# A change to a kernel

A Trainium2 kernel in raw Bass. Each change is traced through the code before it is run; then its result is given, and at the end why.

## The inputs

From the reference program:

~~~python
kernel_name = 'mk_metaformer_d2_conv_nhwc256_r4_bad007'
~~~

The reference program's inputs, by name, type and shape:

~~~text
x: float32 [32, 16, 16, 64]
L0_conv_W_in: float32 [64, 168]
L0_conv_dt_bias: float32 [8]
L0_conv_A_log: float32 [8]
L0_conv_D_param: float32 [8]
L0_conv_ln_gamma: float32 [128]
L0_conv_ln_beta: float32 [128]
L0_conv_W_out: float32 [128, 64]
L0_ffn_gate_w: float32 [64, 8]
L0_ffn_gate_b: float32 [8]
L0_ffn_W1: float32 [8, 64, 128]
L0_ffn_b1: float32 [8, 128]
L0_ffn_W2: float32 [8, 128, 64]
L0_ffn_b2: float32 [8, 64]
L1_conv_gamma_k: float32 [1, 1, 8, 64]
L1_conv_gamma_s: float32 [3, 3, 64, 1]
L1_conv_beta: float32 [64]
L1_conv_beta_outside: float32 [64]
L1_conv_gamma_outside: float32 [64]
L1_ffn_Wg: float32 [64, 8]
L1_ffn_bg: float32 [8]
L1_ffn_W1: float32 [8, 64, 256]
L1_ffn_b1: float32 [8, 256]
L1_ffn_W2: float32 [8, 256, 64]
L1_ffn_b2: float32 [8, 64]
~~~

## The kernel

This version passes the check below. Parts that the changes do not touch are left out, as marked.

~~~python
from contextlib import ExitStack
import numpy as np
import concourse.bass as bass
from concourse import mybir
F32 = mybir.dt.float32
F16 = mybir.dt.float16
ACT = mybir.ActivationFunctionType
ALU = mybir.AluOpType
AX = mybir.AxisListType.X
P = 128
IMAGES, SIDE, C = 32, 16, 64
PIX = SIDE * SIDE
IPG = 4
GROUPS = IMAGES // IPG
TOK = IPG * PIX
T = TOK // P
HALF = TOK // 2
E = 8
PAIRS = E // 2
INNER, STATE, HEADS = 128, 16, 8
HDIM = INNER // HEADS
PROJ = INNER + 2 * STATE + HEADS
CHUNKS = (1, 2)
RING = 8
EXP_LN = "natural_log_exp_and_others"
WS = 16.0
class Count:
    def __init__(self, sem, per):
        self.sem, self.per = sem, per
    def at(self, g, k=None):
        return g * self.per + (self.per if k is None else k)
SLOTS = E * sum(CHUNKS)
LAG = 4
NO_FINAL = (-1, -1, -1, -1)
PE_AT = dict(
    ab=dict(turn_a=13, proj0=17, proj1=19, proj2=20, c_cols=21, state=23, y0=24, y1=26, y_sums=28,
            mix_out=29, turn_b=32, gate=35, send=36),
    cd=dict(turn_c=4, pool0=4, turn_u=11, turn_d=15, gate=16, send=19),
    final=(12, 14, 24, 26))
ACT_AT = dict(
    ab=dict(sums_a=5, turn_a=13, proj0=17, proj1=18, proj2=19, c_cols=21, decay=21, y0=24, y1=26,
            sums_b=30, turn_b=31, top2=35, send=36),
    cd=dict(sums_c=1, turn_c=4, norms=9, sums_d=11, turn_d=14, top2=17, send=18),
    final=NO_FINAL)
DVE_AT = dict(
    ab=dict(centre_a=0, sums_a=7, norm_a=10, decay=21, values=22, state=23, y_sums=28, mix_out=29,
            centre_b=29, sums_b=30, norm_b=31, top2=35, weights=35),
    cd=dict(centre_c=1, sums_c=1, norm_c=3, pool0=5, pool1=6, pool2=7, pool3=7, turn_u=10, centre_d=10,
            sums_d=12, norm_d=14, top2=17, weights=18),
    final=(12, 13, 24, 27))
POOL_AT = dict(
    ab=dict(sums_a=7, norm_a=9, state=26, y_sums=28, sums_b=29),
    cd=dict(sums_c=1, norm_c=2, scale=8, sums_d=12),
    final=NO_FINAL)
SP_AT = dict(
    ab=dict(decay=22, send=35),
    cd=dict(send=21),
    final=NO_FINAL)
STORE_AT = 36
AB_LEAD = 36
def moe_start(layer, g):
    return SLOTS * (g - 1) if layer == 0 else SLOTS * g + E
def ab_start(g):
    return moe_start(0, g) - AB_LEAD
def cd_start(g):
    return moe_start(0, g) + E * CHUNKS[0] + LAG + 2
def final_slots(layer, g, at):
    m = moe_start(layer, g)
    return m + at["final"][2 * layer], m + at["final"][2 * layer + 1]
def walk(moe, final, ab, cd, at, store=None):
    for slot in range(ab_start(0), moe_start(1, GROUPS - 1) + 2 * SLOTS):
        for g in range(GROUPS):
            for layer in range(2):
                s = slot - moe_start(layer, g)
                if 0 <= s < E * CHUNKS[layer] + LAG + 2:
                    moe((layer, g), s)
        for g in range(GROUPS):
            for layer in (1, 0):
                for half in range(2):
                    if slot == final_slots(layer, g, at)[half]:
                        final((layer, g), half)
            if store and slot == moe_start(1, g) + STORE_AT:
                store(g)
            for stage, start, table in ((ab, ab_start(g), at["ab"]), (cd, cd_start(g), at["cd"])):
                for step, s in table.items():
                    if slot == start + s:
                        stage(g, step)
LOADS = {"in": 4, "out": 4, "experts0": 9, "conv1": 7, "experts1": 7}
PREP = {"in": 3, "out": 10, "bias": 11, "experts0": 15, "experts1": 20}
def build_metaformer(nc, x, W_in, dt_bias, A_log, D_param, ln_gamma, ln_beta, W_out, g0_w, g0_b, m0_W1, m0_b1,
                     m0_W2, m0_b2, gamma_k, gamma_s, beta, beta_out, gamma_out, g1_w, g1_b, m1_W1, m1_b1, m1_W2,
                     m1_b2, out):
    ORDER = sorted(((l, g) for l in range(2) for g in range(GROUPS)), key=lambda m: moe_start(*m))
    POS = {m: n for n, m in enumerate(ORDER)}
    CHUNK_BASE = {}
    n = 0
    for m in ORDER:
        CHUNK_BASE[m] = n
        n += E * CHUNKS[m[0]]
    with ExitStack() as ctx:
        def sb(name, shape, dt=F32):
            return ctx.enter_context(nc.sbuf_tensor(name, shape, dt))
        def psum(name, shape, dt=F32):
            return ctx.enter_context(nc.psum_tensor(name, shape, dt))
        def sem(name):
            return ctx.enter_context(nc.semaphore(name))
        def count(name, per):
            return Count(sem(name), per)
        ident16 = sb("ident16", [P, P], F16)
        ident32 = sb("ident32", [P, P])
        fold = sb("fold", [P, C])
# ... lines 112 to 133 left out
        NC = [E * c for c in CHUNKS]
# ... lines 135 to 139 left out
        taps = sb("taps", [P, 9])
        nbias = sb("nbias", [P, 1])
        bo_rep = sb("bo_rep", [P, C])
        go_col = sb("go_col", [P, 1])
        X0 = [sb(f"X0_{i}", [P, T, C]) for i in range(2)]
        X0b = sb("X0b", [P, T, C])
        X1 = [sb(f"X1_{i}", [P, T, C]) for i in range(2)]
        X2 = [sb(f"X2_{i}", [P, T, C]) for i in range(2)]
        X2b = sb("X2b", [P, T, C])
        X3 = [sb(f"X3_{i}", [P, T, C]) for i in range(2)]
        X4 = [sb(f"X4_{i}", [P, T, C]) for i in range(2)]
        xcen = sb("xcen", [P, T, C])
        xsq = sb("xsq", [P, T, C])
        xnrm = xcen
        xcen2 = sb("xcen2", [P, T, C])
        xsq2 = sb("xsq2", [P, T, C])
        xnrm2 = sb("xnrm2", [P, T, C])
        xcen_b = sb("xcen_b", [P, T, C])
        xsq_b = sb("xsq_b", [P, T, C])
# ... lines 159 to 177 left out
        WB = [sb(f"WB{l}", [P, PAIRS, TOK]) for l in range(2)]
        H = sb("H", [P, RING, TOK])
        w1_f = H[:, 0:2, :].rearrange("p n h -> p (n h)")
        w1_f1 = H[:, 2:4, :].rearrange("p n h -> p (n h)")
        ACC = [sb(f"ACC{l}", [P, TOK]) for l in range(2)]
        YW = sb("YW", [P, 4, HALF])
        PAD = sb("PAD", [P, 2 * SIDE + 3, SIDE + 2])
# ... lines 185 to 187 left out
        scratch = [[nc.dram_tensor(f"w_scratch{l}_{i}", [E, TOK], F32).ap() for i in range(2)] for l in range(2)]
# ... lines 189 to 191 left out
        sC = psum("sC", [P, HALF])
# ... lines 193 to 224 left out
        x1s = count("x1s", 1)
        x1v = count("x1v", 1)
        gmm = [count(f"gmm{l}", 1) for l in range(2)]
        GV = 17
        gv = [count(f"gv{l}", GV) for l in range(2)]
        ge = [count(f"ge{l}", 1) for l in range(2)]
        wtr = [count(f"wtr{l}", 1) for l in range(2)]
        wts = [count(f"wts{l}", 1) for l in range(2)]
        w_out = [[sem(f"w_out{l}_{i}") for i in range(2)] for l in range(2)]
        w_in = [[sem(f"w_in{l}_{i}") for i in range(2)] for l in range(2)]
        x2b = count("x2b", 1)
        ctr = count("ctr", 1)
        sqT = count("sqT", 4)
        cmm = count("cmm", 1)
        tap = count("tap", 9)
        nact = count("nact", 2)
        nsc = count("nsc", 1)
        utr = count("utr", 1)
        cz = count("cz", 2)
# ... lines 244 to 246 left out
        scaled = sem("scaled")
        summed = sem("summed")
        ftr = sem("ftr")
        fin = sem("fin")
# ... lines 251 to 253 left out
        def ring_free(m, s):
            if s < RING:
                m = ORDER[POS[m] - 1]
                s += E * CHUNKS[m[0]]
            return 8 * POS[m] + 2 * ((s - RING) // (2 * CHUNKS[m[0]])) + 2
        def y_unit(m, s):
            n = s - LAG
            if not 0 <= n < E * CHUNKS[m[0]]:
                return None
            j, r = divmod(n, 2 * CHUNKS[m[0]])
            return (j, *divmod(r, CHUNKS[m[0]]))
        def sums_until(u):
            return 6 * (u // 8) + max(0, u % 8 - 1)
        A_USES = ("turn_a", "proj0", "proj1", "proj2", "c_cols", "state", "y0", "y1", "y_sums", "mix_out",
                  "turn_b", "gate", "send")
        C_USES = dict(turn_c="turn_c", pool="pool0", turn_u="turn_u", turn_d="turn_d", gate="gate", send="send")
        def previous(uses):
            uses = sorted(uses, key=lambda u: u[0])
            return {u[1:]: b[1:] for b, u in zip(uses, uses[1:])}
        BEFORE_A = previous((ab_start(g) + PE_AT["ab"][k], k, g) for g in range(GROUPS) for k in A_USES)
        BEFORE_C = previous([(cd_start(g) + PE_AT["cd"][at], k, g) for g in range(GROUPS) for k, at in C_USES.items()]
                            + [(final_slots(l, g, PE_AT)[h] - 0.5, ("fin", l, h), g) for g in range(GROUPS) for l in range(2)
                               for h in range(2)])
        def a_read(name, g):
            if (name, g) not in BEFORE_A:
                return zeroed, 1
            name, g = BEFORE_A[(name, g)]
            count, k = {"turn_a": (trS["a"], 1), "proj0": (pjS, 1), "proj1": (pjS, 2), "proj2": (pjS, 3),
                        "c_cols": (ctC, 1), "state": (kvC, 2), "y0": (yev, 2), "y1": (yev, 4), "y_sums": (yvar, 1),
                        "mix_out": (x1s, 1), "turn_b": (trS["b"], 1), "gate": (gv[0], 1),
                        "send": (wts[0], 1)}[name]
            return count.sem, count.at(g, k)
        def c_read(name, g):
            if (name, g) not in BEFORE_C:
                return zeroed, 1
            name, g = BEFORE_C[(name, g)]
            if name[0] == "fin":
                return fin, 2 * POS[(name[1], g)] + name[2] + 1
            count, k = {"turn_c": (sqT, 4), "pool": (tap, 2), "turn_u": (cz, 2), "turn_d": (trS["d"], 1),
                        "gate": (gv[1], 1), "send": (wts[1], 1)}[name]
            return count.sem, count.at(g, k)
        def grouped(dram, g):
            return dram[g].rearrange("m (p k) c -> p m (k c)", k=2)
        def tiled(ap):
            return ap[:, :, :].rearrange("p (m k) c -> p m (k c)", k=2)
        def image_rows(ap):
            return ap.rearrange("p (q r) c -> p q r c", q=2)[:, :, 0:SIDE, :]
        pixels = image_rows(PAD[:, 1:2 * SIDE + 3, 1:SIDE + 1])
        norms = image_rows(nacc[:, :, :])
        def per_tile(ap, width):
            return ap.unsqueeze(2).to_broadcast([P, T, width])
        def per_col(ap, n, width):
            return ap.unsqueeze(1).to_broadcast([P, n, width])
        LN = {
# ... lines 308 to 312 left out
        def parts(L):
            s = LN[L]["s"]
            return s[:, :, 0:C], s[:, :, C:2 * C]
# ... lines 316 to 318 left out
        def _(sp):
            def rep(ap):
                return ap.partition_broadcast(P)
            def both_halves(dst, src):
                return [(dst[half * C:half * C + C], src) for half in range(2)]
            def load(which, pairs):
                assert len(pairs) == LOADS[which]
                for dst, src in pairs:
                    sp.dma_start(dst, src).then_inc(loaded[which], 16)
            sp.dma_start(tiled(X0[0]), grouped(xd, 0)).then_inc(x_loaded[0], 16)
            load("in", both_halves(win_f, W_in) + [(dtb[:, :], rep(dt_bias)), (alog[:, :], rep(A_log))])
            load("out", [(wout_f[:, :], W_out), (gam_col[:, :], ln_gamma.rearrange("(c o) -> c o", o=1)),
# ... lines 331 to 337 left out
            load("conv1", both_halves(taps, gamma_s.rearrange("a b c o -> c (a b o)"))
                 + both_halves(nbias, beta.rearrange("(c o) -> c o", o=1))
                 + both_halves(go_col, gamma_out.rearrange("(c o) -> c o", o=1)) + [(bo_rep[:, :], rep(beta_out))])
            sp.wait_ge(zeroed, 2)
            gk = gamma_k.rearrange("a b i o -> (a b i) o")
            for half in range(2):
                for grp in range(8):
                    r = half * C + grp * 8
                    sp.dma_start(mix[r:r + 8, r:r + 8], gk[:, grp * 8:grp * 8 + 8]).then_inc(mix_loaded, 16)
            load("experts1", both_halves(gw_f[1], g1_w) + [(gb[1][:, :], rep(g1_b)),
                 (b1[1][:, :], m1_b1.rearrange("e (c h) -> h (e c)", h=P)),
                 (w2[1][:, :, :], m1_W2.rearrange("e (c h) f -> h (e c) f", h=P))] + [
                (b2[1][half * C:half * C + C, :], m1_b2.rearrange("(j a) f -> a f j", a=2)[half])
                for half in range(2)])
            for half in range(2):
                sp.dma_start(w1_f1[half * C:half * C + C, :].rearrange("d (e h) -> d e h", e=E),
                             m1_W1.rearrange("e d h -> d e h")).then_inc(w1_loaded, 16)
            def spread_weights(l, g):
                i = g % 2
                sp.wait_ge(wts[l].sem, wts[l].at(g))
                sp.dma_start(scratch[l][i].rearrange("e (t p) -> (e t) p", p=P), wTs[l][:, :]).then_inc(w_out[l][i], 16)
                sp.wait_ge(w_out[l][i], 16 * (g // 2 + 1))
                if g >= 1:
                    sp.wait_ge(scaled, 8 * (POS[(l, g - 1)] + 1))
                for a in range(2):
                    src = scratch[l][i].rearrange("(j a) n -> a j n", a=2)[a]
                    sp.dma_start(WB[l][a * C:a * C + C, :, :], src.partition_broadcast(C)).then_inc(w_in[l][i], 16)
            def ab(g, k):
                if k == "decay" and g + 1 < GROUPS:
                    if g >= 1:
                        sp.wait_ge(x0b.sem, x0b.at(g - 1))
                        sp.wait_ge(ln_v["a"].sem, ln_v["a"].at(g - 1, 2))
                    sp.dma_start(tiled(X0[(g + 1) % 2]), grouped(xd, g + 1)).then_inc(x_loaded[(g + 1) % 2], 16)
                if k == "send":
                    spread_weights(0, g)
            def cd(g, k):
                if k == "send":
                    spread_weights(1, g)
            def moe(m, s):
                pass
            def final(m, half):
                pass
            walk(moe, final, ab, cd, SP_AT)
            for i in range(2):
                sp.wait_ge(x_stored[i], 16 * (GROUPS // 2))
        @block.gpsimd
        def _(pool):
            pool.memset(ident16[:, :], 0.0).then_inc(ident_made, 1)
# ... lines 386 to 390 left out
            pool.wait_ge(ident_made, 4)
            pool.tensor_tensor(fold[:, :], ident32[:, 0:C], ident32[:, C:2 * C], ALU.add).then_inc(ident_made, 1)
            def variance(L, g):
                d, st = LN[L], stat[L]
                pool.wait_ge(ln_v[L].sem, ln_v[L].at(g, 3))
                if L == "a" and g == 0:
                    pool.wait_ge(zeroed, 5)
                pool.tensor_scalar(st[:, 2, :], st[:, 1, :], 1.0 / d["w"], d["eps"], ALU.mult, ALU.add)\
                    .then_inc(ln_p[L].sem, 1)
                pool.wait_ge(ln_p[L].sem, ln_p[L].at(g, 1))
                pool.tensor_tensor(st[:, 3, :], st[:, 2, :], neg_half[:, :], ALU.pow).then_inc(ln_p[L].sem, 1)
            def lo_part(L, g):
                hi, lo = parts(L)
                pool.wait_ge(ln_v[L].sem, ln_v[L].at(g, 5))
                pool.tensor_tensor(lo, LN[L]["n"][:, :, :], hi, ALU.subtract).then_inc(ln_lo[L].sem, 1)
            def ab(g, k):
                if k == "sums_a":
                    variance("a", g)
                elif k == "norm_a":
                    lo_part("a", g)
                elif k == "state":
                    if g == 0:
                        pool.wait_ge(prep, PREP["bias"])
                    if g >= 1:
                        pool.wait_ge(x1v.sem, x1v.at(g - 1))
                    pool.wait_ge(x_loaded[g % 2], 16 * (g // 2 + 1))
                    pool.tensor_tensor(X0b[:, :, :], X0[g % 2][:, :, :], per_col(out_bias[:, :], T, C), ALU.add)\
                        .then_inc(x0b.sem, 1)
                elif k == "y_sums":
                    pool.wait_ge(yvar.sem, yvar.at(g))
                    pool.tensor_tensor(stat["n"][:, 3, :], stat["n"][:, 2, :], neg_half[:, :], ALU.pow)\
                        .then_inc(yrs.sem, 1)
                elif k == "sums_b":
                    variance("b", g)
            def cd(g, k):
                if k == "sums_c":
                    variance("c", g)
                elif k == "norm_c":
                    if g >= 1:
                        pool.wait_ge(cz.sem, cz.at(g - 1))
                    pool.wait_ge(fin, 2 * (POS[(0, g)] + 1))
                    if g == 0:
                        pool.wait_ge(loaded["conv1"], 16 * LOADS["conv1"])
                    pool.tensor_tensor(X2b[:, :, :], X2[g % 2][:, :, :], per_col(bo_rep[:, :], T, C), ALU.add)\
                        .then_inc(x2b.sem, 1)
                elif k == "scale":
                    pool.wait_ge(nact.sem, nact.at(g, 2))
                    pool.tensor_tensor(zT[:, :, :].rearrange("p q (r c) -> p q r c", r=SIDE), norms,
                                       xg[:, :, :].rearrange("p q (r c) -> p q r c", r=SIDE), ALU.mult)\
                        .then_inc(nsc.sem, 1)
                elif k == "sums_d":
                    variance("d", g)
            def moe(m, s):
                unit = y_unit(m, s - 2)
                l = m[0]
                if unit and unit[0] >= 1 and unit[2] == CHUNKS[l] - 1:
                    j, hf, _ = unit
                    u = 8 * POS[m] + 2 * j + hf
                    cols = slice(hf * HALF, (hf + 1) * HALF)
                    pool.wait_ge(scaled, u + 1)
                    if j >= 2:
                        pool.wait_ge(summed, sums_until(u - 2))
                    pool.tensor_tensor(ACC[l][:, cols], ACC[l][:, cols], YW[:, u % 4, :], ALU.add).then_inc(summed, 1)
            def final(m, half):
                pass
            def store(g):
                pool.wait_ge(fin, 2 * (POS[(1, g)] + 1))
                pool.dma_start(grouped(od, g), tiled(X4[g % 2])).then_inc(x_stored[g % 2], 16)
            walk(moe, final, ab, cd, POOL_AT, store)
        @block.scalar
        def _(act):
            act.wait_ge(loaded["in"], 16 * LOADS["in"])
            nc.scalar.activation(expa[:, :], alog[:, :], ACT.Exp).then_inc(prep_act, 1)
            tables = [None]
            def exp_ln_tables():
                if tables[0] != EXP_LN:
                    act.preload_act_table_set(EXP_LN)
                    tables[0] = EXP_LN
            def squares(L, g):
                d = LN[L]
                act.wait_ge(ln_v[L].sem, ln_v[L].at(g, 2))
                nc.scalar.activation(d["q"][:, :, :], d["c"][:, :, :], ACT.Square).then_inc(ln_s[L].sem, 1)
            def evacuate_T(L, g, src, dst, k=None):
                act.wait_ge(tr[L].sem, tr[L].at(g, k))
                nc.scalar.activation(dst, src, ACT.Copy).then_inc(trS[L].sem, 1)
            def gate_exp(l, g):
                act.wait_ge(gv[l].sem, gv[l].at(g, 3))
                exp_ln_tables()
                nc.scalar.activation(gt[l][:, 2], gt[l][:, 1], ACT.Exp).then_inc(ge[l].sem, 1)
            def gate_evac(l, g, src):
                act.wait_ge(wtr[l].sem, wtr[l].at(g))
                if g >= 1:
                    act.wait_ge(w_out[l][(g - 1) % 2], 16 * ((g - 1) // 2 + 1))
                nc.scalar.activation(wTs[l][:, :], src[0:E * T, 0:P], ACT.Copy).then_inc(wts[l].sem, 1)
            def ab(g, k):
                if k == "sums_a":
                    squares("a", g)
                elif k == "turn_a":
                    evacuate_T("a", g, sA16, xTa[:, :])
                elif k in ("proj0", "proj1", "proj2"):
                    n = int(k[-1])
                    tiles = slice(3 * n, min(3 * n + 3, T))
                    cols = (tiles.stop - tiles.start) * PROJ
                    act.wait_ge(pj.sem, pj.at(g, n + 1))
                    nc.scalar.activation(proj[:, tiles, :].rearrange("p t n -> p (t n)"), sA[:, 0:cols], ACT.Copy,
                                         scale=1.0 / WS).then_inc(pjS.sem, 1)
                elif k == "c_cols":
                    act.wait_ge(ct.sem, ct.at(g))
                    nc.scalar.activation(ctS[:, :], sA[0:64, :], ACT.Copy).then_inc(ctC.sem, 1)
                elif k == "decay":
                    act.wait_ge(dtv.sem, dtv.at(g, 2))
                    exp_ln_tables()
                    nc.scalar.activation(zdt[:, 2], zdt[:, 1], ACT.Exp).then_inc(dts.sem, 1)
                    act.wait_ge(dts.sem, dts.at(g, 1))
                    nc.scalar.activation(zdt[:, 3], zdt[:, 2], ACT.Ln, bias=1.0).then_inc(dts.sem, 1)
                elif k in ("y0", "y1"):
                    hf = int(k[-1])
                    cols = slice(hf * HALF, (hf + 1) * HALF)
                    act.wait_ge(ymm.sem, ymm.at(g, hf + 1))
                    nc.scalar.activation(ysq[:, cols], sA[:, :], ACT.Square, scale=1.0 / WS).then_inc(yev.sem, 1)
                    nc.scalar.activation(yT[:, cols], sA[:, :], ACT.Copy, scale=1.0 / WS).then_inc(yev.sem, 1)
                elif k == "sums_b":
                    squares("b", g)
                elif k == "turn_b":
                    if g >= 2:
                        act.wait_ge(h_ready, CHUNK_BASE[(0, g - 2)] + E)
                    evacuate_T("b", g, sA16, xT[0][g % 2][:, :])
                elif k == "top2":
                    gate_exp(0, g)
                elif k == "send":
                    gate_evac(0, g, sA)
            def cd(g, k):
                if k == "sums_c":
                    squares("c", g)
                elif k == "turn_c":
                    act.wait_ge(ctr.sem, ctr.at(g))
                    if g == 0:
                        act.wait_ge(zeroed, 2)
                        act.wait_ge(loaded["conv1"], 16 * LOADS["conv1"])
                    for q in range(2):
                        nc.scalar.activation(
                            pixels[:, q].rearrange("p r (c k) -> p k r c", k=2),
                            sC[:, q * 256:(q + 1) * 256].rearrange("p (k r c) -> p k r c", k=2, c=SIDE // 2),
                            ACT.Square).then_inc(sqT.sem, 1)
                    for q in range(2):
                        nc.scalar.activation(
                            xg[:, q].rearrange("p (n k) -> p k n", k=2),
                            sC[:, q * 256:(q + 1) * 256].rearrange("p (k n) -> p k n", k=2),
                            ACT.Copy, scale=go_col[:, 0:1]).then_inc(sqT.sem, 1)
                elif k == "norms":
                    act.wait_ge(tap.sem, tap.at(g))
                    exp_ln_tables()
                    nc.scalar.activation(norms, norms, ACT.Ln, bias=nbias[:, 0:1]).then_inc(nact.sem, 1)
                    act.wait_ge(nact.sem, nact.at(g, 1))
                    nc.scalar.activation(norms, norms, ACT.Exp, scale=-0.5).then_inc(nact.sem, 1)
                elif k == "sums_d":
                    squares("d", g)
                elif k == "turn_d":
                    if g >= 2:
                        act.wait_ge(h_ready, CHUNK_BASE[(1, g - 2)] + 2 * E)
                    evacuate_T("d", g, sC16, xT[1][g % 2][:, :])
                elif k == "top2":
                    gate_exp(1, g)
                elif k == "send":
                    gate_evac(1, g, sC)
            def final(m, half):
                pass
            def moe(m, s):
                l, g = m
                ch = CHUNKS[l]
                if s < E * ch:
                    tables[0] = None
                    n = CHUNK_BASE[m] + s
                    act.wait_ge(h_ready, n + 1)
                    if n == 0:
                        act.wait_ge(prep, PREP["experts1"])
                        act.wait_ge(loaded["experts0"], 16 * LOADS["experts0"])
                    elif m == (1, 0) and s == 0:
                        act.wait_ge(loaded["experts1"], 16 * LOADS["experts1"])
                    if n >= RING:
                        act.wait_ge(y_ready, ring_free(m, s))
                    j, r = s // (2 * ch), s % (2 * ch)
                    c, a = r // 2, r % 2
                    e = 2 * j + a
                    nc.scalar.activation(H[:, s % RING, :], hP[s % 2][:, :], ACT.Gelu,
                                         bias=b1[l][:, e * ch + c:e * ch + c + 1], scale=1.0 / WS)\
                        .then_inc(gelu_done, 1)
            walk(moe, final, ab, cd, ACT_AT)
        @block.tensor
        def _(pe):
            pe.wait_ge(ident_made, 5)
            def transposes16(L, g, dst, src, after, k=None):
                for sm, v in after:
                    pe.wait_ge(sm, v)
                for t in range(T):
                    mm = nc.tensor.transpose(dst[:, t * P:(t + 1) * P], src(t), ident16[:, :])
                mm.then_inc(tr[L].sem, 1)
            def gate_product(l, g, ps, src):
                if g == 0:
                    pe.wait_ge(prep, PREP[f"experts{l}"])
                pe.wait_ge(trS[("b", "d")[l]].sem, trS[("b", "d")[l]].at(g))
                for t in range(T):
                    for s in range(2):
                        mm = nc.tensor.matmul(ps[:, t * E:(t + 1) * E], src[:, t * P:(t + 1) * P], gw[l][:, s, :],
                                              start=(s == 0), stop=(s == 1))
                mm.then_inc(gmm[l].sem, 1)
            def gate_transpose(l, g, ps):
                pe.wait_ge(gv[l].sem, gv[l].at(g))
                nc.tensor.transpose(ps[0:E * T, 0:P], wgt[l][:, :, :], ident32[:, :]).then_inc(wtr[l].sem, 1)
            def ab(g, k):
# ... lines 601 to 670 left out
                elif k == "send":
                    pe.wait_ge(*a_read(k, g))
                    gate_transpose(0, g, sA)
            def cd(g, k):
                if k == "turn_c":
                    if g == 0:
                        pe.wait_ge(mix_loaded, 16 * 16)
                    pe.wait_ge(*c_read("turn_c", g))
                    pe.wait_ge(ln_v["c"].sem, ln_v["c"].at(g))
                    for n in range(4):
                        mm = nc.tensor.transpose(sC[:, n * P:(n + 1) * P], xnrm2[:, 2 * n:2 * n + 2, :], ident32[:, :])
                    mm.then_inc(ctr.sem, 1)
                elif k == "pool0":
                    pe.wait_ge(*c_read("pool", g))
                    pe.wait_ge(sqT.sem, sqT.at(g))
                    nc.tensor.matmul(sC[:, :].rearrange("p (q r c) -> p q r c", q=2, r=SIDE), mix[:, :],
                                     pixels, start=True, stop=True).then_inc(cmm.sem, 1)
                elif k == "turn_u":
                    pe.wait_ge(*c_read("turn_u", g))
                    pe.wait_ge(nsc.sem, nsc.at(g))
                    for q in range(2):
                        for kk in range(2):
                            src = zT[:, q, kk::2]
                            n = 2 * q + kk
                            mm = nc.tensor.transpose(sC[:, n * P:(n + 1) * P], src, ident32[:, :])
                    mm.then_inc(utr.sem, 1)
                elif k == "turn_d":
                    transposes16("d", g, sC16, lambda t: xsplit2[:, t, :],
                                 [c_read("turn_d", g), (ln_lo["d"].sem, ln_lo["d"].at(g))])
                elif k == "gate":
                    pe.wait_ge(*c_read("gate", g))
                    gate_product(1, g, sC, xT[1][g % 2])
                elif k == "send":
                    pe.wait_ge(*c_read("send", g))
                    gate_transpose(1, g, sC)
            def moe(m, s):
                l, g = m
                ch = CHUNKS[l]
                if s < E * ch:
                    n = CHUNK_BASE[m] + s
                    if s == 0:
                        pe.wait_ge(trS["bd"[l]].sem, trS["bd"[l]].at(g))
                    if n >= 2:
                        pe.wait_ge(gelu_done, n - 1)
                    j, r = s // (2 * ch), s % (2 * ch)
                    c, a = r // 2, r % 2
                    w = (2 * j + a) * ch + c
                    for sp in range(2):
                        for hf in range(2):
                            for b in range(2):
                                mm = nc.tensor.matmul(hP[s % 2][b * C:(b + 1) * C, hf * HALF:(hf + 1) * HALF],
                                                      w1[l][:, sp, w, b * C:(b + 1) * C],
                                                      xT[l][g % 2][:, hf * HALF:(hf + 1) * HALF],
                                                      start=(sp == 0), stop=(sp == 1))
                    mm.then_inc(h_ready, 1)
                unit = y_unit(m, s)
                if unit:
                    j, hf, c = unit
                    u = 8 * POS[m] + 2 * j + hf
                    if g == 0 and j == 0 and hf == 0 and c == 0:
                        pe.wait_ge(loaded[f"experts{l}"], 16 * LOADS[f"experts{l}"])
                    pe.wait_ge(gelu_done, CHUNK_BASE[m] + 2 * ch * j + 2 * c + 2)
                    if c == 0 and u >= 2:
                        pe.wait_ge(scaled, u - 1)
                    for a in range(2):
                        mm = nc.tensor.matmul(yP[hf][a * C:(a + 1) * C, :], w2[l][:, (2 * j + a) * ch + c, :],
                                              H[:, (2 * ch * j + 2 * c + a) % RING, hf * HALF:(hf + 1) * HALF],
                                              start=(c == 0), stop=(c == ch - 1))
                    if c == ch - 1:
                        mm.then_inc(y_ready, 1)
            def final(m, half):
                l, g = m
                pe.wait_ge(*c_read(("fin", l, half), g))
                pe.wait_ge(summed, sums_until(8 * POS[m] + 6 + half))
                for t in range(4):
                    col = (4 * half + t) * P
                    mm = nc.tensor.matmul(sC[:, t * C:(t + 1) * C], ACC[l][:, col:col + P], fold[:, :],
                                          start=True, stop=True)
                mm.then_inc(ftr, 1)
            walk(moe, final, ab, cd, PE_AT)
        @block.vector
        def _(dve):
            v = nc.vector
            steps = [0]
            def did(ins):
                ins.then_inc(prep, 1)
                steps[0] += 1
# ... lines 758 to 765 left out
            dve.wait_ge(zeroed, 6 + E)
            def split(dst_hi, dst_lo, src):
                did(v.tensor_scalar(dst_hi, src, WS, None, ALU.mult))
                dve.wait_ge(prep, steps[0])
                did(v.scalar_tensor_tensor(out=dst_lo, in0=src, scalar=WS, in1=dst_hi, op0=ALU.mult,
                                           op1=ALU.subtract))
# ... lines 772 to 800 left out
                    dve.wait_ge(loaded["experts1"], 16 * LOADS["experts1"])
                    split(gw[1][:, 0, :], gw[1][:, 1, :], gw_f[1][:, :])
                    dve.wait_ge(w1_loaded, 32)
                    split(flat[1][:, 0], flat[1][:, 1], w1_f1[:, :])
                    dve.wait_ge(loaded["conv1"], 16 * LOADS["conv1"])
                    did(v.tensor_scalar(nbias[:, :], nbias[:, :], 1e-6, None, ALU.add))
                assert steps[0] == PREP[which]
            def centre(L, g, waits):
                d, st = LN[L], stat[L]
                xin = d["x"][g % 2]
                for sm, val in waits:
                    dve.wait_ge(sm, val)
                v.tensor_reduce(st[:, 0, :], xin[:, :, :], AX, ALU.add).then_inc(ln_v[L].sem, 1)
                dve.wait_ge(ln_v[L].sem, ln_v[L].at(g, 1))
                v.scalar_tensor_tensor(out=d["c"][:, :, :], in0=per_tile(st[:, 0, :], d["w"]), scalar=-1.0 / d["w"],
                                       in1=xin[:, :, :], op0=ALU.mult, op1=ALU.add).then_inc(ln_v[L].sem, 1)
            def square_sum(L, g):
                dve.wait_ge(ln_s[L].sem, ln_s[L].at(g))
                v.tensor_reduce(stat[L][:, 1, :], LN[L]["q"][:, :, :], AX, ALU.add).then_inc(ln_v[L].sem, 1)
            def normalise(L, g, waits):
                d = LN[L]
# ... lines 822 to 836 left out
                if L in "bd":
                    hi, lo = parts(L)
                    dve.wait_ge(ln_v[L].sem, ln_v[L].at(g, 5))
                    v.tensor_tensor(lo, d["n"][:, :, :], hi, ALU.subtract).then_inc(ln_lo[L].sem, 1)
            def top2(l, g, ps):
                G, S, c = gt[l], gs[l], gv[l]
                def after(k):
                    dve.wait_ge(c.sem, c.at(g, k))
# ... lines 845 to 873 left out
                after(12)
                v.tensor_tensor(G[:, 9], G[:, 4], G[:, 8], ALU.add).then_inc(c.sem, 1)
            def gate_weights(l, g):
                G, S, c = gt[l], gs[l], gv[l]
                def after(k):
                    dve.wait_ge(c.sem, c.at(g, k))
# ... lines 880 to 882 left out
                after(14)
                v.tensor_reduce(S[:, 4], G[:, 2] if l == 0 else G[:, 10], AX, ALU.add).then_inc(c.sem, 1)
                after(15)
                v.reciprocal(S[:, 5], S[:, 4]).then_inc(c.sem, 1)
# ... lines 887 to 889 left out
            def ab(g, k):
# ... lines 891 to 927 left out
                elif k == "state":
                    state = sA[0:64, 0:2 * INNER].rearrange("p (m n) -> p m n", m=2)
                    dve.wait_ge(kv.sem, kv.at(g))
                    v.tensor_reduce(kv_mean[:, :], state, AX, ALU.add).then_inc(kvC.sem, 1)
                    dve.wait_ge(kvC.sem, kvC.at(g, 1))
                    v.scalar_tensor_tensor(out=KVs[:, :].rearrange("p (m n) -> p m n", m=2),
# ... lines 934 to 942 left out
                elif k == "mix_out":
                    dve.wait_ge(omm.sem, omm.at(g))
                    dve.wait_ge(x0b.sem, x0b.at(g))
                    if g >= 2:
                        dve.wait_ge(fin, 2 * (POS[(0, g - 2)] + 1))
                    dve.wait_ge(yrs.sem, yrs.at(g))
                    v.tensor_tensor(X1[g % 2][:, :, :], sA[:, :].rearrange("p (t c) -> p t c", t=T),
# ... lines 950 to 968 left out
            def cd(g, k):
                if k == "centre_c":
                    waits = [(fin, 2 * (POS[(0, g)] + 1))]
                    if g >= 1:
                        waits.append((trS["d"].sem, trS["d"].at(g - 1)))
                    centre("c", g, waits)
                elif k == "sums_c":
                    square_sum("c", g)
                elif k == "norm_c":
                    normalise("c", g, [])
                elif k in ("pool0", "pool1", "pool2", "pool3"):
                    part = int(k[-1])
                    neighbours = [(i, j) for i in range(3) for j in range(3) if (i, j) != (1, 1)]
                    rows = 2 * SIDE + 1
                    if k == "pool0":
                        dve.wait_ge(cmm.sem, cmm.at(g))
                        for q in range(2):
                            v.scalar_tensor_tensor(
                                out=norms[:, q], in0=PAD[:, q * (SIDE + 1):q * (SIDE + 1) + SIDE, 0:SIDE],
                                scalar=taps[:, 0:1], in1=sC[:, q * PIX:(q + 1) * PIX].rearrange("p (r c) -> p r c", r=SIDE),
                                op0=ALU.mult, op1=ALU.add).then_inc(tap.sem, 1)
                    for n in range(max(1, 2 * part), 2 * part + 2):
                        i, j = neighbours[n]
                        dve.wait_ge(tap.sem, tap.at(g, n + 1))
                        v.scalar_tensor_tensor(out=nacc[:, 0:rows, :], in0=PAD[:, i:i + rows, j:j + SIDE],
                                               scalar=taps[:, 3 * i + j:3 * i + j + 1], in1=nacc[:, 0:rows, :],
                                               op0=ALU.mult, op1=ALU.add).then_inc(tap.sem, 1)
                elif k == "turn_u":
                    dve.wait_ge(utr.sem, utr.at(g))
                    dve.wait_ge(x2b.sem, x2b.at(g))
                    if g >= 2:
                        dve.wait_ge(fin, 2 * (POS[(1, g - 2)] + 1))
                    for q in range(2):
                        t4 = slice(4 * q, 4 * q + 4)
                        v.tensor_tensor(X3[g % 2][:, t4, :].rearrange("p (m k) c -> p m k c", k=2),
                                        sC[:, q * PIX:(q + 1) * PIX].rearrange("p (k m c) -> p m k c", k=2, m=2),
                                        X2b[:, t4, :].rearrange("p (m k) c -> p m k c", k=2), ALU.add)\
                            .then_inc(cz.sem, 1)
                elif k == "centre_d":
                    centre("d", g, [(cz.sem, cz.at(g))])
                elif k == "sums_d":
                    square_sum("d", g)
                elif k == "norm_d":
                    normalise("d", g, [])
                elif k == "top2":
                    top2(1, g, sC)
                elif k == "weights":
                    gate_weights(1, g)
            def moe(m, s):
                unit = y_unit(m, s - 1)
                l, g = m
                if unit and unit[2] == CHUNKS[l] - 1:
                    j, hf, _ = unit
                    u = 8 * POS[m] + 2 * j + hf
                    cols = slice(hf * HALF, (hf + 1) * HALF)
                    dve.wait_ge(y_ready, u + 1)
                    if j == 0 and hf == 0:
                        dve.wait_ge(w_in[l][g % 2], 32 * (g // 2 + 1))
                    if j == 0:
                        dst = ACC[l][:, cols]
                        if g >= 1:
                            dve.wait_ge(ftr, 2 * POS[(l, g - 1)] + hf + 1)
                    else:
                        dst = YW[:, u % 4, :]
                        if u >= 4:
                            dve.wait_ge(summed, sums_until(u - 4))
                    v.scalar_tensor_tensor(out=dst, in0=yP[hf][:, :], scalar=b2[l][:, j:j + 1],
                                           in1=WB[l][:, j, cols], op0=ALU.add, op1=ALU.mult).then_inc(scaled, 1)
            def final(m, half):
                l, g = m
                res, dst = (X1, X2) if l == 0 else (X3, X4)
                if l == 1 and g >= 2 and half == 0:
                    dve.wait_ge(x_stored[g % 2], 16 * (g // 2))
                if l == 0 and g >= 2:
                    dve.wait_ge(x2b.sem, x2b.at(g - 2))
                dve.wait_ge(ftr, 2 * POS[m] + half + 1)
                ps = sC[:, 0:4 * C].rearrange("p (t c) -> p t c", t=4)
                t4 = slice(4 * half, 4 * half + 4)
                v.tensor_tensor(dst[g % 2][:, t4, :], ps, res[g % 2][:, t4, :], ALU.add).then_inc(fin, 1)
            walk(moe, final, ab, cd, DVE_AT)
_INS = ["x", "L0_conv_W_in", "L0_conv_dt_bias", "L0_conv_A_log", "L0_conv_D_param", "L0_conv_ln_gamma",
        "L0_conv_ln_beta", "L0_conv_W_out", "L0_ffn_gate_w", "L0_ffn_gate_b", "L0_ffn_W1", "L0_ffn_b1", "L0_ffn_W2",
        "L0_ffn_b2", "L1_conv_gamma_k", "L1_conv_gamma_s", "L1_conv_beta", "L1_conv_beta_outside",
        "L1_conv_gamma_outside", "L1_ffn_Wg", "L1_ffn_bg", "L1_ffn_W1", "L1_ffn_b1", "L1_ffn_W2", "L1_ffn_b2"]
def kernel(**inputs):
    import concourse.bacc as bacc
    from concourse.bass_utils import run_bass_kernel_spmd
    nc = bacc.Bacc("TRN2", target_bir_lowering=False, num_devices=1)
    arrays, args = {}, []
    for name in _INS:
        a = np.ascontiguousarray(inputs[name])
        arrays[f"in_{name}"] = a
        args.append(nc.dram_tensor(f"in_{name}", a.shape, mybir.dt.from_np(a.dtype), kind="ExternalInput").ap())
    shape = (IMAGES, SIDE, SIDE, C)
    args.append(nc.dram_tensor("out_0", shape, F32, kind="ExternalOutput").ap())
# ... lines 1064 to 1067 left out
~~~

## The check

Each version is built for the chip and then run in the instruction-level simulator with its race detector on. The run must end, and the outputs must be finite and agree with the reference within bounds. A version can fail by a data race, a semaphore race, a deadlock, NaN or inf, wrong values, a read of memory that it has not written, or a refusal by the build. The simulator fills memory that was never written with NaN and refuses most reads of bytes that still belong to an earlier tile.

## Change 1, to the kernel above

~~~diff
--- before.py
+++ after.py
@@ -31,39 +31,44 @@
         return g * self.per + (self.per if k is None else k)
 SLOTS = E * sum(CHUNKS)
 LAG = 4
+DEPTH = 2
 NO_FINAL = (-1, -1, -1, -1)
 PE_AT = dict(
     ab=dict(turn_a=13, proj0=17, proj1=19, proj2=20, c_cols=21, state=23, y0=24, y1=26, y_sums=28,
             mix_out=29, turn_b=32, gate=35, send=36),
-    cd=dict(turn_c=4, pool0=4, turn_u=11, turn_d=15, gate=16, send=19),
-    final=(12, 14, 24, 26))
+    cd=dict(turn_c=5, pool0=6, turn_u=13, turn_d=20, gate=22, send=25),
+    final=(13, 16, 24, 26))
 ACT_AT = dict(
     ab=dict(sums_a=5, turn_a=13, proj0=17, proj1=18, proj2=19, c_cols=21, decay=21, y0=24, y1=26,
             sums_b=30, turn_b=31, top2=35, send=36),
-    cd=dict(sums_c=1, turn_c=4, norms=9, sums_d=11, turn_d=14, top2=17, send=18),
+    cd=dict(sums_c=1, turn_c=5, norms=11, sums_d=16, turn_d=20, top2=23, send=25),
     final=NO_FINAL)
 DVE_AT = dict(
     ab=dict(centre_a=0, sums_a=7, norm_a=10, decay=21, values=22, state=23, y_sums=28, mix_out=29,
             centre_b=29, sums_b=30, norm_b=31, top2=35, weights=35),
-    cd=dict(centre_c=1, sums_c=1, norm_c=3, pool0=5, pool1=6, pool2=7, pool3=7, turn_u=10, centre_d=10,
-            sums_d=12, norm_d=14, top2=17, weights=18),
-    final=(12, 13, 24, 27))
+    cd=dict(centre_c=0, sums_c=1, norm_c=3, pool0=7, pool1=8, pool2=9, pool3=10, turn_u=14, centre_d=15,
+            sums_d=16, norm_d=18, top2=23, weights=24),
+    final=(13, 16, 24, 26))
 POOL_AT = dict(
     ab=dict(sums_a=7, norm_a=9, state=26, y_sums=28, sums_b=29),
-    cd=dict(sums_c=1, norm_c=2, scale=8, sums_d=12),
+    cd=dict(sums_c=1, norm_c=2, scale=12, sums_d=16),
     final=NO_FINAL)
 SP_AT = dict(
     ab=dict(decay=22, send=35),
-    cd=dict(send=21),
+    cd=dict(send=26, piece1=30, piece2=34, piece3=38),
     final=NO_FINAL)
 STORE_AT = 36
 AB_LEAD = 36
 def moe_start(layer, g):
-    return SLOTS * (g - 1) if layer == 0 else SLOTS * g + E
+    if layer == 0:
+        return SLOTS * (g - DEPTH)
+    if g + DEPTH < GROUPS:
+        return SLOTS * g + E
+    return moe_start(1, g - 1) + E * CHUNKS[1]
 def ab_start(g):
     return moe_start(0, g) - AB_LEAD
 def cd_start(g):
-    return moe_start(0, g) + E * CHUNKS[0] + LAG + 2
+    return moe_start(0, g) + E * CHUNKS[0] + LAG + 4
 def final_slots(layer, g, at):
     m = moe_start(layer, g)
     return m + at["final"][2 * layer], m + at["final"][2 * layer + 1]
@@ -146,7 +151,7 @@
         X1 = [sb(f"X1_{i}", [P, T, C]) for i in range(2)]
         X2 = [sb(f"X2_{i}", [P, T, C]) for i in range(2)]
         X2b = sb("X2b", [P, T, C])
-        X3 = [sb(f"X3_{i}", [P, T, C]) for i in range(2)]
+        X3 = [sb(f"X3_{i}", [P, T, C]) for i in range(3)]
         X4 = [sb(f"X4_{i}", [P, T, C]) for i in range(2)]
         xcen = sb("xcen", [P, T, C])
         xsq = sb("xsq", [P, T, C])
@@ -231,7 +236,7 @@
         wtr = [count(f"wtr{l}", 1) for l in range(2)]
         wts = [count(f"wts{l}", 1) for l in range(2)]
         w_out = [[sem(f"w_out{l}_{i}") for i in range(2)] for l in range(2)]
-        w_in = [[sem(f"w_in{l}_{i}") for i in range(2)] for l in range(2)]
+        w_in = [[sem(f"w_in{l}_{j}") for j in range(PAIRS)] for l in range(2)]
         x2b = count("x2b", 1)
         ctr = count("ctr", 1)
         sqT = count("sqT", 4)
@@ -357,11 +362,13 @@
                 sp.wait_ge(wts[l].sem, wts[l].at(g))
                 sp.dma_start(scratch[l][i].rearrange("e (t p) -> (e t) p", p=P), wTs[l][:, :]).then_inc(w_out[l][i], 16)
                 sp.wait_ge(w_out[l][i], 16 * (g // 2 + 1))
+            def spread_piece(l, g, j):
                 if g >= 1:
-                    sp.wait_ge(scaled, 8 * (POS[(l, g - 1)] + 1))
+                    sp.wait_ge(scaled, 8 * POS[(l, g - 1)] + 2 * j + 2)
                 for a in range(2):
-                    src = scratch[l][i].rearrange("(j a) n -> a j n", a=2)[a]
-                    sp.dma_start(WB[l][a * C:a * C + C, :, :], src.partition_broadcast(C)).then_inc(w_in[l][i], 16)
+                    sp.dma_start(WB[l][a * C:a * C + C, j, :],
+                                 scratch[l][g % 2][2 * j + a:2 * j + a + 1, :].partition_broadcast(C)
+                                 .rearrange("c a n -> c (a n)")).then_inc(w_in[l][j], 16)
             def ab(g, k):
                 if k == "decay" and g + 1 < GROUPS:
                     if g >= 1:
@@ -370,9 +377,14 @@
                     sp.dma_start(tiled(X0[(g + 1) % 2]), grouped(xd, g + 1)).then_inc(x_loaded[(g + 1) % 2], 16)
                 if k == "send":
                     spread_weights(0, g)
+                    for j in range(PAIRS):
+                        spread_piece(0, g, j)
             def cd(g, k):
                 if k == "send":
                     spread_weights(1, g)
+                    spread_piece(1, g, 0)
+                elif k in ("piece1", "piece2", "piece3"):
+                    spread_piece(1, g, int(k[-1]))
             def moe(m, s):
                 pass
             def final(m, half):
@@ -807,7 +819,7 @@
                 assert steps[0] == PREP[which]
             def centre(L, g, waits):
                 d, st = LN[L], stat[L]
-                xin = d["x"][g % 2]
+                xin = d["x"][g % len(d["x"])]
                 for sm, val in waits:
                     dve.wait_ge(sm, val)
                 v.tensor_reduce(st[:, 0, :], xin[:, :, :], AX, ALU.add).then_inc(ln_v[L].sem, 1)
@@ -996,11 +1008,11 @@
                 elif k == "turn_u":
                     dve.wait_ge(utr.sem, utr.at(g))
                     dve.wait_ge(x2b.sem, x2b.at(g))
-                    if g >= 2:
-                        dve.wait_ge(fin, 2 * (POS[(1, g - 2)] + 1))
+                    if g >= 3:
+                        dve.wait_ge(fin, 2 * (POS[(1, g - 3)] + 1))
                     for q in range(2):
                         t4 = slice(4 * q, 4 * q + 4)
-                        v.tensor_tensor(X3[g % 2][:, t4, :].rearrange("p (m k) c -> p m k c", k=2),
+                        v.tensor_tensor(X3[g % 3][:, t4, :].rearrange("p (m k) c -> p m k c", k=2),
                                         sC[:, q * PIX:(q + 1) * PIX].rearrange("p (k m c) -> p m k c", k=2, m=2),
                                         X2b[:, t4, :].rearrange("p (m k) c -> p m k c", k=2), ALU.add)\
                             .then_inc(cz.sem, 1)
@@ -1022,8 +1034,8 @@
                     u = 8 * POS[m] + 2 * j + hf
                     cols = slice(hf * HALF, (hf + 1) * HALF)
                     dve.wait_ge(y_ready, u + 1)
-                    if j == 0 and hf == 0:
-                        dve.wait_ge(w_in[l][g % 2], 32 * (g // 2 + 1))
+                    if hf == 0:
+                        dve.wait_ge(w_in[l][j], 32 * (g + 1))
                     if j == 0:
                         dst = ACC[l][:, cols]
                         if g >= 1:
@@ -1044,7 +1056,7 @@
                 dve.wait_ge(ftr, 2 * POS[m] + half + 1)
                 ps = sC[:, 0:4 * C].rearrange("p (t c) -> p t c", t=4)
                 t4 = slice(4 * half, 4 * half + 4)
-                v.tensor_tensor(dst[g % 2][:, t4, :], ps, res[g % 2][:, t4, :], ALU.add).then_inc(fin, 1)
+                v.tensor_tensor(dst[g % 2][:, t4, :], ps, res[g % len(res)][:, t4, :], ALU.add).then_inc(fin, 1)
             walk(moe, final, ab, cd, DVE_AT)
 _INS = ["x", "L0_conv_W_in", "L0_conv_dt_bias", "L0_conv_A_log", "L0_conv_D_param", "L0_conv_ln_gamma",
         "L0_conv_ln_beta", "L0_conv_W_out", "L0_ffn_gate_w", "L0_ffn_gate_b", "L0_ffn_W1", "L0_ffn_b1", "L0_ffn_W2",
~~~

### Trace

1. The diff, hunk by hunk.
 - Tables: `DEPTH = 2`; new cd slots for PE, ACT, DVE, Pool and SP, and new final slots for PE and DVE; `moe_start` gives layer 0 a lead of two groups and packs the last layer-1 groups at `E * CHUNKS[1]`; `cd_start` moves by 2. This touches the program order of every engine, and `ORDER`, `POS`, `CHUNK_BASE`, `BEFORE_C`.
 - `X3` gets a third buffer of 8*64*4 = 2048 bytes per partition.
 - `w_in` goes from one semaphore per parity to one per pair j.
 - `spread_weights` is split; `spread_piece(l, g, j)` loads `WB[l][:, j, :]` from `scratch[l][g % 2]`.
 - SP's ab and cd call the pieces.
 - `centre` indexes by `len(d["x"])`.
 - `turn_u` writes `X3[g % 3]` and waits on `fin` of group g-3.
 - DVE `moe` waits on `w_in[l][j]` at every hf 0.
 - `final` reads `res[g % len(res)]`.

2. Slots, worked out. SLOTS = 24. `moe_start(0,g)` = 24g-48, so -48 to 120. `moe_start(1,g)` = 24g+8 for g = 0..5 (8 to 128), then 144 for g = 6 and 160 for g = 7. `ab_start` = 24g-84 and `cd_start` = 24g-32. `ORDER` is (0,0), (0,1), (0,2), (1,0), (0,3), (1,1), ..., (0,7), (1,5), (1,6), (1,7), so `POS` of the last three is 13, 14, 15. Layer-0 finals sit at +13 and +16, layer-1 finals at +24 and +26: (1,4) at 128/130, (0,7) at 133/136, (1,5) at 152/154, (1,6) at 168/170, (1,7) at 184/186. That is `POS` order, so the `fin` and `ftr` counts stay consistent.

3. `sC` sharing. Modulo 24, PE uses it at turn_u 5, final-1 8 and 10, turn_d 12, final-0 13, gate 14, final-0 16, send 17, turn_c 21, pool 22. Does the final at 16 wait for DVE weights, which come later in the same DVE slot? `"gate": (gv[1], 1)` asks only for the first of 17 increments, produced by top2 at slot 15. No cycle arises there. Other readers (DVE turn_u at 6, DVE finals at 8, 10, 13 and 16, ACT turn_d at 12, ACT send at 17, ACT turn_c at 21, DVE pool0 at 23) come before the next PE use. The body of `top2` is partly left out.

4. `w_in` counting. Each piece adds 2 x 16 = 32 for each group, and DVE waits for `32 * (g + 1)`. Could group g+1's increments satisfy group g's wait? `sp.wait_ge(scaled, 8 * POS[(l, g - 1)] + 2 * j + 2)` stands before each piece, and DVE raises `scaled` that far only after its own `w_in` wait for the earlier group. The two groups are ordered, and the DMA skill page's warning about two in-flight transfers on one semaphore does not bite: both halves together must reach the full count.

5. `WB` and `scratch` reuse. The same `scaled` wait covers overwriting pair j. `scratch[1][g % 2]` is rewritten at slot 24g-6; pieces of g-1 ran by 24g-18, and their waits imply that the reads of g-2 had landed. The operand `[2*j+a : 2*j+a+1, :].partition_broadcast(C)` merged to `[C, TOK]` matches the destination. Piece slots for layer 1: 24g-6, -2, +2, +6, while DVE finishes pair j of (1,g-1) at 24g-8, -4, 0, +4. For g = 7 the pieces fall at 162, 166, 170, 174 and DVE needs them at 166, 170, 174, 178. Closed.

6. `X3`. turn_u(g) writes at 24g-18 and final(1,g) reads until 24g+34, so turn_u(g+2) at 24g+30 needs the third buffer. Group g+3 waits `fin` at `2 * (POS[(1, g - 3)] + 1)`, which covers both halves. For `centre_d` the entry of `LN` is left out.

7. `centre_c` at cd+0 = 24g-32 shares its slot with final(0,g) half 1; `walk` runs finals before stages, so DVE's own `fin` wait follows that increment in program order. xT[1]: turn_d(7) at 156 waits for `h_ready` of (1,5), whose last h product is at 143. Store(7) is at 196, inside the range that ends at 208.

8. `ACC[1]` and the packed tail. DVE writes ACC for j = 0 after `dve.wait_ge(ftr, 2 * POS[(l, g - 1)] + hf + 1)`. In the middle, g = 3: `moe(1,3)` starts at 80, its first unit (n = 1, s = 6) falls at 86, and the PE final of (1,2) at 56+24 = 80. This is in order. At the tail, g = 6: the start is 144, so the first unit falls at slot 150, while PE's final of (1,5) is at 128+24 = 152. DVE's wait is for `ftr` >= 2*13+1 = 27, which is exactly that later final's half 0.

9. Can PE reach slot 152's final while DVE stands at slot 150? `walk` emits `moe` before `final` within a slot. At slot 152 PE runs `moe((1,6), 8)`: `y_unit` gives n = 4, j = 1, hf = 0, c = 0, hence u = 8*14+2 = 114. The code then has `if c == 0 and u >= 2: pe.wait_ge(scaled, u - 1)`, i.e. `scaled` >= 113. DVE's unit 111, the last of (1,5), is at slot 148 and brings `scaled` to 112. The 113th increment is unit 112, the very instruction held behind `ftr` >= 27.

10. Is there another source? `ftr` is incremented only in PE's `final`; 13 earlier moes give 26. `scaled` is incremented only in DVE's `moe`. Both waits sit in the engines' own streams ahead of the instruction the other needs, so PE waits for DVE and DVE for PE. No timing changes this. Group 7 repeats it at slots 166 and 168.

11. Weighing. The third X3 buffer, the per-pair semaphores and the `sC` order hold on the printed lines. The packed tail makes a certain cycle: DVE at slot 150 waits for `ftr` 27, PE at slot 152 waits for `scaled` 113 before issuing that final. No race or wrong access was found ahead of it. The forecast is a deadlock when (1,6) begins its first output pair.

Verdict before the run: it deadlocks (chance of passing: 3 in 100).

### Result

The version deadlocked.

~~~text
DeadlockException: Deadlock detected!
simulate(): machine quiescent with 19 timeline(s) still parked — deadlock:
  Core 0: DVE waits for PE, PE waits for DVE.
  Core 0: DVE is stuck at I-7562 (TensorScalarPtr, kernel.py:1047): ftr (Sem188) is 26 and must be >= 27. PE I-5452 (Matmult, kernel.py:759) would add 1, but comes 6 instructions after I-5445, where PE is stuck; 5 more instructions would add to it.
  Core 0: PE is stuck at I-5445 (Matmult, kernel.py:748): scaled (Sem186) is 112 and must be >= 113. DVE I-7562 (TensorScalarPtr, kernel.py:1047) would add 1, but DVE is stuck at it; 15
~~~

## Trying a fix

Steps 8 and 9 found it: DVE's unit 112 needs `ftr` 27; PE, at `scaled` 113, stands before that final. Both finals must precede PE's slots 152 and 154. Slot 151 also needs `cz` before DVE's slot 150, so DVE's `turn_u` moves too. The message is cut.

~~~diff
--- before.py
+++ after.py
@@ -38,5 +38,5 @@
             mix_out=29, turn_b=32, gate=35, send=36),
     cd=dict(turn_c=5, pool0=6, turn_u=13, turn_d=20, gate=22, send=25),
-    final=(13, 16, 24, 26))
+    final=(13, 16, 23, 25))
 ACT_AT = dict(
     ab=dict(sums_a=5, turn_a=13, proj0=17, proj1=18, proj2=19, c_cols=21, decay=21, y0=24, y1=26,
@@ -47,7 +47,7 @@
     ab=dict(centre_a=0, sums_a=7, norm_a=10, decay=21, values=22, state=23, y_sums=28, mix_out=29,
             centre_b=29, sums_b=30, norm_b=31, top2=35, weights=35),
-    cd=dict(centre_c=0, sums_c=1, norm_c=3, pool0=7, pool1=8, pool2=9, pool3=10, turn_u=14, centre_d=15,
+    cd=dict(centre_c=0, sums_c=1, norm_c=3, pool0=7, pool1=8, pool2=9, pool3=10, turn_u=13, centre_d=15,
             sums_d=16, norm_d=18, top2=23, weights=24),
-    final=(13, 16, 24, 26))
+    final=(13, 16, 23, 26))
 POOL_AT = dict(
     ab=dict(sums_a=7, norm_a=9, state=26, y_sums=28, sums_b=29),
~~~

PE issues the finals of (1,5) at 151 and 153, before its `scaled` waits at 152 and 154. DVE drains `turn_u` of group 7 at 149 and half 0 at 151, so `cz` and `fin` arrive in time. Group 6 does the same at 167 and 169. Counts and `POS` order are unchanged. The remaining risk is a wait in a left-out stage, or a fault later in the tail that the deadlock hid. Chance of passing: 85 in 100.

The patched version passed the check.

The run confirms that the two packed boundaries complete and that the moved slots pass; it was not run on a chip. The patch cures the cycle and keeps every part of the change. PE's two layer-1 finals and DVE's half 0 come one slot earlier in all groups, DVE's half 1 stays at +26, and DVE's `turn_u` loses its slot of distance from PE's. The hunks were not tested alone. A second buffer for layer 1's `ACC` would be another place to mend, if space allows.

## Why change 1 failed

The rule comes from the code: each engine issues its stream in the order of `walk`, so a release that stands behind a wait on the next writer can never arrive. Before the change layer-1 moes lay 24 slots apart, and PE's final of one group preceded the next group's first unit by 6 slots. A chip would hang too (not run): the Trainium skill's page "Debugging Trainium Hangs" names unsatisfiable semaphore waits as a usual cause.

The trace in hindsight. Steps 8 to 10 decided it, and they hold. Step 3 leans on the partly left-out `top2`, and step 6 leaves the `LN` entry open. The patched version passed with the third X3 buffer and the per-pair `w_in` counts kept, so the check raised no objection to them; the first deadlock alone did not test the tail beyond it. The `sC` order of step 3 holds with PE's layer-1 finals up to group 5 at 7 and 9 modulo 24 and DVE's `turn_u` at 5.

To carry over. When a schedule packs stages closer together, recompute for each reused buffer what the releasing instruction needs: the waits ahead of it in its engine's stream, its own waits, and whatever must come before the instructions that meet them. None of these may need the next writer. The release need not have the earlier slot: in the patched version PE issues at slot 151 the final that DVE waits for at slot 150.
